# A change to a kernel

A Trainium2 kernel in raw Bass. Each change is traced through the code before it is run; then its result is given, and at the end why.

## The inputs

The reference program's inputs, by name, type and shape:

~~~text
x: float32 [32, 64, 128, 128]
L0_conv_W_Q: float32 [8, 64, 8]
L0_conv_W_K: float32 [8, 64, 8]
L0_conv_W_V: float32 [8, 64, 8]
L0_conv_W_O: float32 [64, 64]
L0_conv_ffn1_w: float32 [64, 64]
L0_conv_ffn1_b: float32 [64]
L0_conv_ffn2_w: float32 [64, 64]
L0_conv_ffn2_b: float32 [64]
L0_conv_g1: float32 [64]
L0_conv_b1: float32 [64]
L0_conv_g2: float32 [64]
L0_conv_b2: float32 [64]
L1_conv_norm1_g: float32 [64]
L1_conv_norm1_b: float32 [64]
L1_conv_fgn_l1_w: float32 [32, 128]
L1_conv_fgn_dw_w: float32 [32, 1, 3, 3]
L1_conv_fgn_gc_w: float32 [32, 32]
L1_conv_fgn_gc_b: float32 [32]
L1_conv_fgn_head_w: float32 [1152, 32]
L1_conv_fgn_head_b: float32 [1152]
L1_conv_norm2_g: float32 [64]
L1_conv_norm2_b: float32 [64]
L1_conv_ffn1_w: float32 [128, 64]
L1_conv_ffn_dw_w: float32 [128, 1, 3, 3]
L1_conv_se1_w: float32 [32, 128]
L1_conv_se1_b: float32 [32]
L1_conv_se2_w: float32 [128, 32]
L1_conv_se2_b: float32 [128]
L1_conv_ffn2_w: float32 [64, 128]
L1_conv_ffn2_b: float32 [64]
~~~

## The kernel

This version passes the check below. Parts that the changes do not touch are left out, as marked.

~~~python
from contextlib import ExitStack
import concourse.bass as bass
from concourse import mybir
F32 = mybir.dt.float32
F32R = mybir.dt.float32r
ALU = mybir.AluOpType
ACT = mybir.ActivationFunctionType
X = mybir.AxisListType.X
P = 128
C = 64
H = W = 128
KX = W // 2 + 1
KG = 33
NH, HD = 8, 8
RPC = 4
CH = RPC * W
NCH = (H // 2) // RPC
NY = 32
FG = 32
NQ = 4
QY = H // NQ
KR = 5
NK = KX // KR
FN = KR * QY
T9 = 9
PI = 3.1415925025939941
HALF_PI = 1.5707963267948966
TINY = 1e-30
SET_LN_EXP = 6
SET_SIGMOID = 2
HEAD_W1H2, HEAD_B1, HEAD_B2, HEAD_W1H1, HEAD_W2H1 = 0, FG, FG + 1, 2 * FG, 3 * FG
HEAD_GROUPS = (HEAD_W1H2, HEAD_W1H1, HEAD_W2H1)
VECS = ["g1", "b1", "f1b", "f2b", "g2", "b2", "n1g", "n1b", "n2g", "n2b", "ob", "gcb", "se2b",
        "se1b", "gate_mul", "gate_add", "minus_b2", "eps", "half_pi", "three", "tiny_mag", "tiny", "minus4", "se2b3", "f2c"]
NLOADED = VECS.index("eps")
def build(nc, x, vec, tabs, wqkv, wo, f1t, f2, l1t, dwt, gct, head, head_b, w1t, d9, se1t, se2t, w2t, ones, out):
    n_img = x.shape[0]
    ctx = ExitStack()
    with ctx:
        def sb(name, n, parts=P, dtype=F32):
            return ctx.enter_context(nc.sbuf_tensor(name, [parts, n], dtype))
        def sem(name):
            return ctx.enter_context(nc.semaphore(name))
        TB = sb("tables", 3 * P + 130 + 3 * 256 + P)
        o = [0]
        def tab(n):
            o[0] += n
            return TB[:, o[0] - n:o[0]]
        IDN, CEN, ONE = tab(P), tab(P), tab(P)
        DFTW = tab(130)
        DRE, DIM = tab(256), tab(256)
        ICS = tab(256)
        IFW = tab(P)
        V = sb("vectors", len(VECS))
        WQ = sb("w_qkv", 3 * 2 * C)
        WO = sb("w_o", P)
        W1 = sb("w_ffn1", P)
        W2 = sb("w_ffn2", P)
        LW = sb("w_local", NQ * P)
        DW = sb("w_dw", T9)
        GC = sb("w_gate", P)
        HW = sb("w_head", T9 * P)
        NEGI = sb("neg_identity", P, dtype=F32R)
        CW1 = sb("w_conv1", T9 * P, dtype=F32R)
        CW2 = sb("w_conv2", T9 * P, dtype=F32R)
        PR = sb("parts", T9 * P + 2 * FN + 4 * FN, dtype=F32R)
        SE1 = sb("w_se1", FG)
        SE2 = sb("w_se2", P, FG)
        WF = sb("w_out", 2 * P)
        SM = sb("small", 64)
        XC = sb("x_chan", NCH * CH)
        AR = sb("arena", 35844)
        PS = ctx.enter_context(nc.psum_tensor("ps", [P, 8, 512], F32))
        def vec_of(name, parts=P):
            i = VECS.index(name)
            return V[0:parts, i:i + 1]
        def area(off, n):
            return AR[:, off:off + n]
        XP1 = area(0, 8192)
        o[0] = 8192
        def part(n):
            o[0] += n
            return area(o[0] - n, n)
        PROD = part(RPC * 2 * 512)
        PV = [part(RPC * 2 * 512) for _ in range(2)]
        QS = [part(RPC * 384) for _ in range(2)]
        XN = [part(CH) for _ in range(4)]
        SC, EX, PB, OS, Y0, Y1 = (part(CH) for _ in range(6))
        SQ = [part(CH) for _ in range(3)]
        RS = [part(CH) for _ in range(3)]
        XH = [part(CH) for _ in range(3)]
        XT = part(CH)
        MX, SU, RI = part(C), part(C), part(C)
        AF = area(8192, 2 * KG * P)
        RE, IM, MG, TT = (area(16640 + i * KG * H, KG * H) for i in range(4))
        MPW = H + 2
        MP = area(0, (KX + 2) * MPW)
        LPW = QY + 2
        LP = area(8710, (KX + 2) * LPW)
        AC, UU = area(31200, KX * QY), area(13068, KX * QY)
        LOC = area(16640, NQ * KX * QY)
        HWG = PR[:, 0:T9 * P]
        MXF = [PR[:, T9 * P + i * FN:T9 * P + (i + 1) * FN] for i in range(2)]
        LOCP = [PR[:, T9 * P + (2 + i) * FN:T9 * P + (3 + i) * FN] for i in range(4)]
        FMP = area(24960, KX * H)
        PD = [area(8710 + i * T9 * FN, T9 * FN) for i in range(4)]
        EE = [area(14470, T9 * FN), area(33280, T9 * FN)]
        DEN = [area(15910 + i * FN, FN) for i in range(2)]
        RDN = [area(34720 + i * FN, FN) for i in range(4)]
        LSUM, GMUL = SM[:, 40:45], SM[:, 45:46]
        FM2, FP2 = area(0, KG * H), area(4224, KG * H)
        SN, CO = area(8448, KG * H), area(12672, KG * H)
        ZA, ZB = area(16896, C * P), area(25088, C * P)
        BF = area(0, C * P)
        XPW = W + 2
        XP = area(0, (H + 2) * XPW)
        HID = area(16900, H * W)
        o[0] = 33284
        SQE = part(CH)
        RSE = SQE
        XNE = [part(CH) for _ in range(2)]
        XW = [PR[:, i * 6 * XPW:(i + 1) * 6 * XPW] for i in range(2)]
        UE = [part(CH) for _ in range(2)]
        OB = [area(i * CH, CH) for i in range(4)]
        WS = area(4 * CH, 2 * P)
        SUMH = SM[:, 8:8 + NY]
# ... lines 127 to 129 left out
        WN = area((2 * T9 + 1) * P, P)
# ... lines 131 to 171 left out
        s_probs = sem("s_probs")
        s_dft_w_made = sem("s_dft_w_made")
        s_dft_h_made = sem("s_dft_h_made")
        s_mag_squared = sem("s_mag_squared")
        s_re_copied = sem("s_re_copied")
        s_im_copied = sem("s_im_copied")
        s_re_square = sem("s_re_square")
        s_im_square = sem("s_im_square")
        s_im_square_last = sem("s_im_square_last")
        s_mag_ln = sem("s_mag_ln")
        s_mag = sem("s_mag")
        s_im_abs = sem("s_im_abs")
        s_phase_den_ln = sem("s_phase_den_ln")
        s_im_factor = sem("s_im_factor")
        s_im_factor_last = sem("s_im_factor_last")
        s_phase_den = sem("s_phase_den")
        s_mag_done = sem("s_mag_done")
        s_mag_done_last = sem("s_mag_done_last")
        s_half_tan = sem("s_half_tan")
        s_half_angle = sem("s_half_angle")
        s_phase_den_inv = sem("s_phase_den_inv")
        s_im_sign = sem("s_im_sign")
        s_borders_zeroed = sem("s_borders_zeroed")
        s_phase_done = sem("s_phase_done")
        s_spectrum_padded = sem("s_spectrum_padded")
        s_local_copied = sem("s_local_copied")
        s_local_made = sem("s_local_made")
        s_local_sum = sem("s_local_sum")
        s_gate_logit = sem("s_gate_logit")
        s_dw_taps = sem("s_dw_taps")
        s_local_relu3 = sem("s_local_relu3")
        s_gate = sem("s_gate")
        s_local_swish = sem("s_local_swish")
        s_head_in_part1 = sem("s_head_in_part1")
        s_head_in_made = sem("s_head_in_made")
        s_rows_part1 = sem("s_rows_part1")
        s_rows_made = sem("s_rows_made")
        s_gate_factor = sem("s_gate_factor")
        s_head_part1 = sem("s_head_part1")
        s_head_gated = sem("s_head_gated")
        s_filt_logits = sem("s_filt_logits")
        s_filt_shifted = sem("s_filt_shifted")
        s_filtered = sem("s_filtered")
        s_filt_weighted = sem("s_filt_weighted")
        s_filt_max = sem("s_filt_max")
        s_filt_exp = sem("s_filt_exp")
        s_filt_sum_inv = sem("s_filt_sum_inv")
        s_filt_sum = sem("s_filt_sum")
        s_filt_products = sem("s_filt_products")
        s_filt_ln = sem("s_filt_ln")
        s_im_made = sem("s_im_made")
        s_re_made = sem("s_re_made")
        s_spec_transposed = sem("s_spec_transposed")
        s_idft_h_made = sem("s_idft_h_made")
        s_x2_done = sem("s_x2_done")
# ... lines 227 to 238 left out
        s_hidden_sum = sem("s_hidden_sum")
        s_se1_made = sem("s_se1_made")
        s_se1_relu = sem("s_se1_relu")
        s_se2_made = sem("s_se2_made")
        s_w_out_scaled = sem("s_w_out_scaled")
        s_projected = sem("s_projected")
        s_out_ready = sem("s_out_ready")
        s_conv_relu3 = sem("s_conv_relu3")
        s_ln4 = sem("s_ln4")
        s_rstd4 = sem("s_rstd4")
        s_normed4 = sem("s_normed4")
        s_se2_relu = sem("s_se2_relu")
        s_se_gate = sem("s_se_gate")
        s_weights_zeroed = sem("s_weights_zeroed")
        s_weights_loaded = sem("s_weights_loaded")
        s_weights_made = sem("s_weights_made")
        s_vec_constants = sem("s_vec_constants")
        s_ffn2_folded = sem("s_ffn2_folded")
        s_dft_w_copied = [sem(f"s_dft_w_copied{i}") for i in range(2)]
        s_idft_h_copied = [sem(f"s_idft_h_copied{i}") for i in range(2)]
        s_spec_copied = [sem(f"s_spec_copied{i}") for i in range(2)]
        s_rows_moved = [sem(f"s_rows_moved{i}") for i in range(4)]
        s_written = [sem(f"s_written{i}") for i in range(4)]
        s_x_loaded = [sem(f"s_x_loaded{i}") for i in range(2)]
        s_filtered_moved = [sem(f"s_filtered_moved{i}") for i in range(4)]
        s_local_moved = [sem(f"s_local_moved{i}") for i in range(2)]
        def bank(b, n=512, off=0):
            return PS[:, b, off:off + n]
        lay3 = lambda a, n: a.rearrange("p (a b) -> p a b", b=n)
        def later(n, least=1):
            return not isinstance(n, int) or n >= least
        SUM_FIRST, SUM_THEN = (0, 1), (2, 3)
        QKV_BANK = (2, 3, 0, 2)
        XFIRST = 2
        def a_pe(pe, im, k, u, live):
            qk, _, at, ff, nm, tr = live
            if qk:
                if isinstance(k, int) and k == 0:
                    pe.wait_ge(s_x_loaded[0], (im + 1) * (XFIRST * 32))
                if isinstance(k, int) and k == 2 * XFIRST:
                    pe.wait_ge(s_x_loaded[1], (im + 1) * ((NCH // 2 - XFIRST) * 32))
                if later(k):
                    pe.wait_ge(s_qkv_copied, im * (NCH * RPC) + RPC * k)
                pe.matmul(bank(0), CEN, XC[:, bass.ds(k * CH, CH)], start=True, stop=True).then_inc(s_centred1, 1)
            if ff:
                pe.wait_ge(s_attn_relu, im * NCH + k - 2)
                pe.matmul(bank(5), W1[:, :], Y0, start=True, stop=True).then_inc(s_ffn1_made, 1)
            if qk:
                pe.wait_ge(s_square1, im * NCH + k + 1)
# ... lines 288 to 310 left out
            def sum_values(rows):
                pvv = PV[u % 2].rearrange("p (m r c) -> p r m c", r=RPC, m=NH)
                for r in rows:
                    for m in range(NH // 2):
                        i = pe.matmul(bank(4, W, r * W), pvv[:, r, m], IDN, start=(r == 0 and m == 0),
                                      stop=(r == RPC - 1 and m == NH // 2 - 1), skip_group_check=True)
                return i
# ... lines 318 to 345 left out
            if at:
# ... lines 347 to 350 left out
                pe.matmul(bank(5), IDN, XN[(u - 2) % 4], start=False, stop=True).then_inc(s_attn_projected, 1)
        def rstd(act, im, k, src, dst, var, last_read, ln, done):
            act.wait_ge(var, im * NCH + k + 1)
            if later(k):
                act.wait_ge(last_read, im * NCH + k)
            act.activation(dst, src, ACT.Ln, bias=vec_of("eps")).then_inc(ln, 1)
            act.wait_ge(ln, im * NCH + k + 1)
            act.activation(dst, dst, ACT.Exp, scale=-0.5).then_inc(done, 1)
        def a_act(act, im, k, u, live):
            qk, sm, at, ff, nm, tr = live
# ... lines 361 to 373 left out
            if tr:
                kk = k - 5
                act.wait_ge(s_transposed, im * NCH + kk + 1)
                dst = XP1.rearrange("p (s h c) -> p s h c", s=2, c=C)[:, :, bass.ds(kk * RPC, RPC), :]
                act.activation(dst, bank(5).rearrange("p (r s c) -> p s r c", r=RPC, s=2), ACT.Copy).then_inc(s_pixels_copied, 1)
            if qk:
                act.wait_ge(s_scaled1, im * NCH + k + 1)
                act.activation(XN[u % 4], XH[0], ACT.Identity, bias=vec_of("b1")).then_inc(s_normed1, 1)
            if sm:
                kk = k - 1
                act.wait_ge(s_scores_shifted, im * NCH + kk + 1)
                act.activation(EX, SC, ACT.Exp, scale=HD ** -0.5).then_inc(s_score_exp, 1)
            if ff:
                rstd(act, im, k - 3, bank(1), RS[1], s_var2, s_scaled2, s_ln2, s_rstd2)
            def take_qkv(rows):
                qsv = QS[u % 2].rearrange("p (j r c) -> p r j c", j=3, r=RPC)
                for r in rows:
                    act.wait_ge(s_qkv_made, im * (NCH * RPC) + RPC * k + r + 1)
                    act.activation(qsv[:, r], bank(QKV_BANK[r], 384).rearrange("p (j c) -> p j c", j=3),
                                   ACT.Copy).then_inc(s_qkv_copied, 1)
            if qk:
                if later(k, 2):
# ... lines 396 to 404 left out
            if at:
                act.wait_ge(s_attn_summed, im * NCH + k - 1)
                act.activation(OS, bank(4), ACT.Copy).then_inc(s_attn_copied, 1)
            if ff:
                act.wait_ge(s_centred3, im * NCH + k - 2)
# ... lines 410 to 413 left out
        def a_dve(dve, im, k, u, live):
            qk, sm, _, ff, nm, _ = live
            if sm:
# ... lines 417 to 419 left out
                if later(kk):
                    dve.wait_ge(s_score_exp, im * NCH + kk)
                dve.tensor_reduce(SC, lay3(PROD, HD), X, ALU.add).then_inc(s_scores, 1)
            if qk:
                dve.wait_ge(s_rstd1, im * NCH + k + 1)
# ... lines 425 to 441 left out
            if sm:
                kk = k - 1
                ex = lay3(EX, NH)
                dve.wait_ge(s_score_exp, im * NCH + kk + 1)
                dve.tensor_reduce(SU, ex, X, ALU.add).then_inc(s_exp_sum, 1)
                dve.wait_ge(s_exp_sum, im * NCH + kk + 1)
                dve.reciprocal(RI, SU).then_inc(s_exp_sum_inv, 1)
                dve.wait_ge(s_exp_sum_inv, im * NCH + kk + 1)
                if later(kk):
                    dve.wait_ge(s_pv_products, im * NCH + kk)
                dve.tensor_tensor(lay3(PB, NH), ex, RI.unsqueeze(2).broadcast_to([P, C, NH]), ALU.mult).then_inc(s_probs, 1)
            if ff:
                kk = k - 3
# ... lines 455 to 457 left out
                dve.scalar_tensor_tensor(out=XH[1], in0=bank(6), scalar=vec_of("f2c"), in1=RS[1],
                                         op0=ALU.add, op1=ALU.mult).then_inc(s_scaled2, 1)
                dve.wait_ge(s_scaled2, im * NCH + kk + 1)
                dve.scalar_tensor_tensor(out=XH[1], in0=XH[1], scalar=vec_of("g2"), in1=XC[:, bass.ds(kk * CH, CH)],
                                         op0=ALU.mult, op1=ALU.add).then_inc(s_residual_added, 1)
            if qk:
                q = QS[u % 2].rearrange("p (j g n d) -> p j g n d", j=3, g=2 * RPC, n=NH)
# ... lines 465 to 469 left out
                dve.tensor_tensor(pr, q[:, 0].unsqueeze(3).broadcast_to(shape),
                                  q[:, 1].unsqueeze(2).broadcast_to(shape), ALU.mult).then_inc(s_qk_products, 1)
        def a_pool(pool, im, k, u, live):
            if live[1]:
                kk = k - 1
                pool.wait_ge(s_probs, im * NCH + kk + 1)
                if later(kk, 2):
                    pool.wait_ge(s_attn_summed, im * NCH + kk - 1)
                v = QS[(u - 1) % 2].rearrange("p (j r s m d) -> p j r s m d", j=3, r=RPC, s=2, m=NH)[:, 2]
                pb = PB.rearrange("p (r s n m) -> p r s n m", r=RPC, s=2, n=NH)
# ... lines 480 to 485 left out
                i.then_inc(s_pv_products, 1)
                pool.wait_ge(s_pv_products, im * NCH + kk + 1)
                n = NH // 2 * CH
                pool.tensor_tensor(tile_[:, 0:n], tile_[:, 0:n], tile_[:, n:2 * n], ALU.add).then_inc(s_pv_halved, 1)
        def pipeline(eng, stage, im):
            live = lambda k: tuple(0 <= k - j < NCH for j in range(6))
            for k in range(8):
                stage(eng, im, k, k % 4, live(k))
            with eng.Fori(2, NCH // 4) as k4:
                for u in range(4):
                    stage(eng, im, k4 * 4 + u, u, (True,) * 6)
            for k in range(NCH, NCH + 5):
                stage(eng, im, k, k % 4, live(k))
# ... lines 499 to 501 left out
        ENDS = (NB2 // 2, NB2 - 2, NB2)
        NP = len(ENDS)
        PIECES = [(B2[a][0], sum(n for _, n in B2[a:b])) for a, b in zip((0,) + ENDS, ENDS)]
        af = AF.rearrange("p (r k m) -> p r k m", r=2, k=KG)
        afc = AF.rearrange("p (r k g c) -> p r k g c", r=2, k=KG, g=2)
        def piece(a, p):
            return a[:, PIECES[p][0] * H:(PIECES[p][0] + PIECES[p][1]) * H]
# ... lines 509 to 533 left out
        def b1_evac(eng, im, me, copy):
            for g, (c0, n) in enumerate(B1):
                if g % 2 == me:
                    eng.wait_ge(s_dft_w_made, im * NB1 + g + 1)
                    src = bank(g % 4, n * 130).rearrange("p (c r k) -> p r k c", c=n, r=2)
                    for h in range(2):
                        i = copy(afc[:, :, :, h, c0:c0 + n], src[:, :, 32 * h:32 * h + KG])
                    i.then_inc(s_dft_w_copied[me], 1)
        def b_act(act, im):
            b1_evac(act, im, 0, lambda o_, i_: act.activation(o_, i_, ACT.Copy))
            def power(dst, src, p, expo, bias, ready, ln, done):
                act.wait_ge(ready, im * NP + p + 1)
                act.activation(piece(dst, p), piece(src, p), ACT.Ln, bias=vec_of(bias)).then_inc(ln, 1)
                act.wait_ge(ln, im * NP + p + 1)
                act.activation(piece(dst, p), piece(dst, p), ACT.Exp, scale=expo).then_inc(done, 1)
            def magnitude(p):
                power(MG, MG, p, 0.5, "tiny", s_mag_squared, s_mag_ln, s_mag)
            def absolute(p):
                act.wait_ge(s_mag_squared, im * NP + p + 1)
                act.activation(piece(TT, p), piece(IM, p), ACT.Abs).then_inc(s_im_abs, 1)
            def inverse(p):
                power(TT, TT, p, -1.0, "tiny", s_phase_den, s_phase_den_ln, s_phase_den_inv)
            def re_square(p):
                act.wait_ge(s_re_copied, im * NB2 + ENDS[p])
                act.activation(piece(MG, p), piece(RE, p), ACT.Square).then_inc(s_re_square, 1)
            for g, (k0, n) in enumerate(B2):
                act.wait_ge(s_dft_h_made, im * NB2 + g + 1)
                act.activation(RE[:, k0 * H:(k0 + n) * H], bank(2 * (g % 4), n * H), ACT.Copy).then_inc(s_re_copied, 1)
                if g == ENDS[0] - 1:
                    re_square(0)
# ... lines 564 to 579 left out
            act.activation(piece(MG, 2), piece(MG, 2), ACT.Identity, bias=vec_of("tiny_mag")).then_inc(s_mag_done_last, 1)
            act.wait_ge(s_im_sign, (im + 1) * NP)
            act.activation(piece(IM, 2), piece(IM, 2), ACT.Copy, scale=-4.0).then_inc(s_im_factor_last, 1)
            for p in range(NP):
                act.wait_ge(s_half_tan, im * NP + p + 1)
                act.activation(piece(RE, p), piece(RE, p), ACT.Arctan).then_inc(s_half_angle, 1)
        def b_dve(dve, im):
            b1_evac(dve, im, 1, lambda o_, i_: dve.tensor_copy(o_, i_))
            def sums(p):
                dve.wait_ge(s_re_square, im * NP + p + 1)
                if p < NP - 1:
                    dve.wait_ge(s_im_square, im * (NP - 1) + p + 1)
                else:
                    dve.wait_ge(s_im_square_last, im + 1)
                dve.tensor_tensor(piece(MG, p), piece(MG, p), piece(TT, p), ALU.add).then_inc(s_mag_squared, 1)
            def denominator(p):
                dve.wait_ge(s_im_abs, im * NP + p + 1)
                dve.tensor_scalar(piece(IM, p), piece(IM, p), 0.0, 0.5, ALU.is_ge, ALU.subtract).then_inc(s_im_sign, 1)
                dve.wait_ge(s_mag, im * NP + p + 1)
                dve.tensor_tensor(piece(TT, p), piece(TT, p), piece(MG, p), ALU.add).then_inc(s_phase_den, 1)
            def half_tan(p):
                dve.wait_ge(s_phase_den_inv, im * NP + p + 1)
                dve.scalar_tensor_tensor(out=piece(RE, p), in0=piece(RE, p), scalar=TINY, in1=piece(TT, p),
                                         op0=ALU.add, op1=ALU.mult).then_inc(s_half_tan, 1)
            for g, (k0, n) in enumerate(B2):
                dve.wait_ge(s_dft_h_made, im * NB2 + g + 1)
                dve.tensor_copy(IM[:, k0 * H:(k0 + n) * H], bank(2 * (g % 4) + 1, n * H)).then_inc(s_im_copied, 1)
                if g == ENDS[0]:
                    sums(0)
# ... lines 609 to 618 left out
            dve.wait_ge(s_dft_h_made, (im + 1) * NB2)
            dve.memset(mp[:, 0:KX + 2:KX + 1, :], 0.0).then_inc(s_borders_zeroed, 1)
            dve.memset(mp[:, 1:KX + 1, 0:MPW:MPW - 1], 0.0).then_inc(s_borders_zeroed, 1)
            dve.memset(lp[:, 0:KX + 2:KX + 1, :], 0.0).then_inc(s_borders_zeroed, 1)
            for p in range(NP):
                dve.wait_ge(s_half_angle, im * NP + p + 1)
                if p < NP - 1:
                    dve.wait_ge(s_im_factor, im * (NP - 1) + p + 1)
                else:
                    dve.wait_ge(s_im_factor_last, im + 1)
                dve.scalar_tensor_tensor(out=piece(RE, p), in0=piece(RE, p), scalar=0.5 * HALF_PI, in1=piece(IM, p),
                                         op0=ALU.subtract, op1=ALU.mult).then_inc(s_phase_done, 1)
        def b_pool(pool, im):
            whole = lambda name, p: vec_of(name).broadcast_to([P, PIECES[p][1] * H])
            for p in range(NP - 1):
                pool.wait_ge(s_im_copied, im * NB2 + ENDS[p])
                pool.tensor_tensor(piece(TT, p), piece(IM, p), piece(IM, p), ALU.mult).then_inc(s_im_square, 1)
            for p in range(NP - 1):
                pool.wait_ge(s_phase_den, im * NP + p + 1)
                pool.tensor_tensor(piece(MG, p), piece(MG, p), whole("tiny_mag", p), ALU.add).then_inc(s_mag_done, 1)
                pool.tensor_tensor(piece(IM, p), piece(IM, p), whole("minus4", p), ALU.mult).then_inc(s_im_factor, 1)
        mp = MP.rearrange("p (k y) -> p k y", y=MPW)
        lp = LP.rearrange("p (k y) -> p k y", y=LPW)
        xpv = XP.rearrange("p (r c) -> p r c", c=XPW)
        def b_sync(sp, im):
            sp.wait_ge(s_dft_h_made, (im + 1) * NB2)
            for lo, src in ((0, MG), (C, RE)):
                for p, (k0, n) in enumerate(PIECES):
                    if src is RE:
                        sp.wait_ge(s_phase_done, im * NP + p + 1)
                    elif p < NP - 1:
                        sp.wait_ge(s_mag_done, im * (NP - 1) + p + 1)
                    else:
                        sp.wait_ge(s_mag_done_last, im + 1)
                    v = lay3(src, H)
                    k1 = max(k0, 1)
                    sp.dma_start(mp[lo:lo + C, 1 + k0:1 + k0 + n, 1:1 + H], v[0:C, k0:k0 + n]).then_inc(s_spectrum_padded, 16)
                    sp.dma_start(mp[lo:lo + C, 33 + k1:33 + k0 + n, 1:1 + H], v[C:P, k1:k0 + n]).then_inc(s_spectrum_padded, 16)
        C1R = 13
        NC1 = KX // C1R
        def c_pe(pe, im):
            pe.wait_ge(s_spectrum_padded, (im + 1) * (64 * NP))
            pe.wait_ge(s_borders_zeroed, (im + 1) * 3)
            for g in range(NC1):
                if g >= 2:
                    pe.wait_ge(s_local_copied, im * NC1 + g - 1)
                for q in range(NQ):
                    i = pe.matmul(bank(g % 2, C1R * LPW), LW[:, q * P:(q + 1) * P],
                                  mp[:, 1 + g * C1R:1 + (g + 1) * C1R, q * QY:q * QY + LPW],
                                  start=(q == 0), stop=(q == NQ - 1))
                i.then_inc(s_local_made, 1)
            pe.wait_ge(s_local_sum, im + 1)
            pe.matmul(bank(2, 1), GC[:, :], SM[:, 0:1], start=True, stop=True).then_inc(s_gate_logit, 1)
        CUT = [0] + [C1R * (g + 1) - 1 for g in range(NC1 - 1)] + [KX]
        FIRST = 3
        def cut(a, g):
            return a[:, CUT[g] * QY:CUT[g + 1] * QY]
        def c_act(act, im):
            load_set(act, SET_SIGMOID)
            for g in range(NC1 + 1):
                if g < NC1:
                    act.wait_ge(s_local_made, im * NC1 + g + 1)
                    act.activation(lp[:, 1 + g * C1R:1 + (g + 1) * C1R], lay3(bank(g % 2, C1R * LPW), LPW),
                                   ACT.Copy).then_inc(s_local_copied, 1)
                if g >= 1:
                    act.wait_ge(s_dw_taps, (im * NC1 + g) * T9)
                    act.activation(cut(UU, g - 1), cut(AC, g - 1), ACT.Relu, bias=vec_of("three")).then_inc(s_local_relu3, 1)
            act.wait_ge(s_gate_logit, im + 1)
            act.activation(SM[:, 1:2], bank(2, 1), ACT.Sigmoid, bias=vec_of("gcb"),
                           scale=1.0 / (6 * KX * H)).then_inc(s_gate, 1)
            act.wait_ge(s_gate_factor, im + 1)
            act.activation(HWG, HW[:, :], ACT.Copy, scale=GMUL).then_inc(s_head_part1, 1)
        def c_dve(dve, im):
            dve.wait_ge(s_borders_zeroed, (im + 1) * 3)
            a3 = lay3(AC, QY)
            def swish(g):
                dve.wait_ge(s_local_relu3, im * NC1 + g + 1)
                dve.scalar_tensor_tensor(out=cut(AC, g), in0=cut(UU, g), scalar=6.0, in1=cut(AC, g), op0=ALU.min,
                                         op1=ALU.mult, accum_out=LSUM[:, g:g + 1]).then_inc(s_local_swish, 1)
            for g in range(NC1):
                dve.wait_ge(s_local_copied, im * NC1 + g + 1)
                k0, k1 = CUT[g], CUT[g + 1]
                for t in range(T9):
                    src = lp[:, k0 + t % 3:k1 + t % 3, t // 3:t // 3 + QY]
                    w = DW[:, t:t + 1]
                    if t == 0:
                        dve.tensor_scalar(a3[:, k0:k1], src, w, None, ALU.mult).then_inc(s_dw_taps, 1)
                    else:
                        dve.wait_ge(s_dw_taps, (im * NC1 + g) * T9 + t)
                        dve.scalar_tensor_tensor(out=a3[:, k0:k1], in0=src, scalar=w, in1=a3[:, k0:k1], op0=ALU.mult,
                                                 op1=ALU.add).then_inc(s_dw_taps, 1)
                if g >= 1:
                    swish(g - 1)
            swish(NC1 - 1)
            dve.wait_ge(s_local_swish, (im + 1) * NC1)
            dve.tensor_reduce(SM[:, 0:1], LSUM, X, ALU.add).then_inc(s_local_sum, 1)
            dve.wait_ge(s_gate, im + 1)
            dve.tensor_scalar(GMUL, SM[:, 1:2], vec_of("gate_mul"), vec_of("gate_add"), ALU.mult,
                              ALU.add).then_inc(s_gate_factor, 1)
            dve.wait_ge(s_head_part1, im + 1)
            r = slice(HEAD_W2H1, HEAD_W2H1 + FG)
            dve.scalar_tensor_tensor(out=HWG[r], in0=HW[r, :], scalar=SM[r, 45:46], in1=HWG[r],
                                     op0=ALU.mult, op1=ALU.subtract).then_inc(s_head_gated, 1)
        MOVES = (3 * NQ * 16 + 16, 3 * NQ * 16)
        def c_sync(sp, im):
            loc = LOC.rearrange("p (q k) -> p q k", q=NQ)
            for half, (g0, g1) in enumerate(((0, FIRST), (FIRST, NC1))):
                sp.wait_ge(s_local_swish, im * NC1 + g1)
                cols = slice(CUT[g0] * QY, CUT[g1] * QY)
                for q in range(NQ):
                    for row in HEAD_GROUPS:
                        sp.dma_start(loc[row:row + FG, q, cols],
                                     AC[q * FG:(q + 1) * FG, cols]).then_inc(s_local_moved[half], 16)
                if half == 0:
                    sp.dma_start(LOC[HEAD_B1:HEAD_B2 + 1, :], ones).then_inc(s_local_moved[0], 16)
        NF = NQ * NK
        def at(n_g, n_q, lag, full):
            if not full and not 0 <= n_g * NQ + n_q - lag < NF:
                return None
            g, q = n_g + (n_q - lag) // NQ, (n_q - lag) % NQ
            return g, q, g * NQ + q
        def logits(q):
            return PS[:, 3 * (q % 2):3 * (q % 2) + 3, 0:3 * FN].rearrange("p b (t n) -> p b t n", t=3)
        def head_in(g, q):
            return LOC.rearrange("p (q k) -> p q k", q=NQ)[:, q, bass.ds(g * FN, FN)]
        def d_pe(pe, im, g0, q0, full):
            if now := at(g0, q0, 1, full):
                _, q, n = now
# ... lines 747 to 770 left out
        def d_dve(dve, im, g0, q0, full):
# ... lines 772 to 785 left out
            if last := at(g0, q0, 2, full):
                _, q, n = last
                dve.wait_ge(s_filt_exp, im * NF + n + 1)
                if later(n, 2):
                    dve.wait_ge(s_filt_sum_inv, im * NF + n - 1)
                dve.tensor_reduce(DEN[q % 2], EE[q % 2].rearrange("p (t n) -> p n t", t=T9), X, ALU.add).then_inc(s_filt_sum, 1)
            if old := at(g0, q0, 4, full):
                g, q, n = old
                dve.wait_ge(s_filt_weighted, im * NF + n + 1)
                dve.wait_ge(s_filt_sum_inv, im * NF + n + 1)
                dst = lay3(FMP, H)[:, bass.ds(g * KR, KR), q * QY:(q + 1) * QY]
                dve.tensor_tensor(dst, lay3(bank(6 + q % 2, FN), QY), lay3(RDN[q], QY), ALU.mult).then_inc(s_filtered, 1)
        def d_act(act, im, g0, q0, full):
            if nxt := at(g0, q0, 0, full):
# ... lines 800 to 802 left out
                if later(n, 4):
                    act.wait_ge(s_filt_logits, im * NF + n - 3)
                act.activation(LOCP[q], head_in(g, q), ACT.Copy).then_inc(s_head_in_part1, 1)
            if now := at(g0, q0, 1, full):
                _, q, n = now
# ... lines 808 to 813 left out
            if last := at(g0, q0, 2, full):
# ... lines 815 to 819 left out
                act.wait_ge(s_filt_ln, im * NF + n + 1)
                act.activation(RDN[q], RDN[q], ACT.Exp, scale=-1.0).then_inc(s_filt_sum_inv, 1)
        def d_pool(pool, im, g0, q0, full):
            if now := at(g0, q0, 1, full):
                g, q, n = now
                pool.wait_ge(s_filt_exp, im * NF + n + 1)
                if later(n, 4):
                    pool.wait_ge(s_filt_weighted, im * NF + n - 3)
                for i in range(3):
                    e = EE[q % 2].rearrange("p (i j k y) -> p i j k y", i=3, j=3, k=KR)[:, i]
# ... lines 830 to 834 left out
        def filter_loop(eng, stage, im):
            for g in range(2):
                for q in range(NQ):
                    stage(eng, im, g, q, False)
            with eng.Fori(2, NK) as g:
                for q in range(NQ):
                    stage(eng, im, g, q, True)
            for q in range(4):
                stage(eng, im, NK, q, False)
        TG = [(0, 1)] + [(k, min(4, 32 - k)) for k in range(1, 32, 4)] + [(32, 1)]
        NT = 2 * len(TG)
        za, zb = (a.rearrange("p (c k) -> p c k", k=P) for a in (ZA, ZB))
        bfc = BF.rearrange("p (h s c) -> p s h c", h=H // 2, s=2)
        def dve_turn(n):
            return (n ^ 1) + 1
        HALVES = ((0, 17), (17, KG))
        def half(a, p):
            return a[:, HALVES[p][0] * H:HALVES[p][1] * H]
        def e_sync(sp, im):
            sp.wait_ge(s_filtered, (im + 1) * NF)
            f = lay3(FMP, H)
            for i, (src, dst) in enumerate(((f[C:P], FP2), (f[0:C], FM2))):
                for p, (k0, k1) in enumerate(HALVES):
                    for g in range(2):
                        sp.dma_start(lay3(dst, H)[g * C:(g + 1) * C, k0:k1],
                                     src[:, 32 * g + k0:32 * g + k1]).then_inc(s_filtered_moved[2 * i + p], 16)
        def e_pe(pe, im):
            n = 0
# ... lines 863 to 888 left out
            for k in range(NCH):
# ... lines 890 to 895 left out
                i.then_inc(s_idft_w_made, 1)
        def e_zcopy(im, me, eng, n, real, k0, m, emit):
            src = bank(n % 4, m * P).rearrange("p (t g c) -> p g c t", t=m, g=2)
            first = (real and me == 0) or (not real and me == 1)
# ... lines 900 to 909 left out
        def e_act(act, im):
# ... lines 911 to 913 left out
            for p in range(2):
                act.activation(half(CO, p), half(FP2, p), ACT.Abs).then_inc(s_angle_abs, 1)
                act.wait_ge(s_angle_abs, im * 2 + p + 1)
                act.activation(half(CO, p), half(CO, p), ACT.Sin, bias=vec_of("half_pi"), scale=-1.0).then_inc(s_cos_made, 1)
            n = 0
            for real in (False, True):
# ... lines 920 to 959 left out
        def convs(k):
            if isinstance(k, int):
                first = [(max(2 * k - 7, 0), k - 3)] if 3 <= k <= NCH + 3 else []
                second = [(2 * k - 6, k + 13)] if 4 <= k <= NCH + 2 else []
                return first, second
            return [(k * 2 - 7, k - 3)], [(k * 2 - 6, k + 13)]
        def first_bank(m, u):
            return 0 if isinstance(m, int) and m == 0 else (2 * u - 7) % 4
        def f_pe(pe, im):
            def conv(m, mu, y):
                if later(m, 4):
                    pe.wait_ge(s_hidden_done, im * NY + m - 3)
                pe.wait_ge(s_rows_made, im * NY + m + 1)
                for t in range(T9):
                    src = lay3(XW[mu % 2], XPW)[:, t // 3:t // 3 + 4, t % 3:t % 3 + W]
                    for w in (CW2, CW1):
                        i = pe.matmul(bank(2 + mu % 4), w[:, t * P:(t + 1) * P], src,
                                      start=(t == 0 and w is CW2), stop=(t == T9 - 1 and w is CW1))
                i.then_inc(s_conv_made, 1)
# ... lines 979 to 1005 left out
            def project(k, u):
                for h in range(2):
                    i = pe.matmul(bank(2 + u), WS[:, h * P:(h + 1) * P], HID[:, bass.ds(k * CH + h * (H * W // 2), CH)],
                                  start=(h == 0), stop=(h == 1))
                i.then_inc(s_projected, 1)
# ... lines 1011 to 1016 left out
        def f_act(act, im):
            def relu3(m, mu):
                act.wait_ge(s_conv_made, im * NY + m + 1)
                if later(m, 2):
                    act.wait_ge(s_hidden_done, im * NY + m - 1)
                act.activation(UE[mu % 2], bank(2 + mu % 4), ACT.Relu, bias=vec_of("three")).then_inc(s_conv_relu3, 1)
            def part1(m, mu, y):
                if later(m, 2):
                    act.wait_ge(s_conv_made, im * NY + m - 1)
                act.activation(lay3(XW[mu % 2], XPW), xpv[:, bass.ds(y * 4, 6), :], ACT.Copy).then_inc(s_rows_part1, 1)
            def moved(k, u, rnd):
                r = rnd - 1 if u < 1 else rnd
                act.wait_ge(s_rows_moved[(u - 1) % 4], (im * (NCH // 4) + r + 1) * 64)
            def step(k, u, rnd):
# ... lines 1031 to 1040 left out
                if norm:
                    act.wait_ge(s_var4, im * NCH + k + 1)
                    act.activation(RSE, bank(1), ACT.Ln, bias=vec_of("eps")).then_inc(s_ln4, 1)
                    act.wait_ge(s_ln4, im * NCH + k + 1)
                    act.activation(RSE, RSE, ACT.Exp, scale=-0.5).then_inc(s_rstd4, 1)
                    act.wait_ge(s_scaled4, im * NCH + k + 1)
                    act.activation(XNE[u % 2], XNE[u % 2], ACT.Identity, bias=vec_of("n2b")).then_inc(s_normed4, 1)
# ... lines 1048 to 1064 left out
            act.activation(SM[0:FG, 3:4], bank(6, 1)[0:FG], ACT.Relu, bias=vec_of("se1b", FG),
                           scale=1.0 / (6 * H * W)).then_inc(s_se1_relu, 1)
            act.wait_ge(s_se2_made, im + 1)
            act.activation(SM[:, 4:5], bank(6, 1, 8), ACT.Relu, bias=vec_of("se2b3")).then_inc(s_se2_relu, 1)
        def f_dve(dve, im):
            def swish(m, mu, y):
                dve.wait_ge(s_conv_relu3, im * NY + m + 1)
                dve.scalar_tensor_tensor(out=HID[:, bass.ds(y * CH, CH)], in0=UE[mu % 2], scalar=6.0,
                                         in1=bank(2 + mu % 4), op0=ALU.min, op1=ALU.mult,
                                         accum_out=SM[:, bass.ds(m + 8, 1)]).then_inc(s_hidden_done, 1)
            def part2(m, mu, y):
                hi = slice(C, P)
                dve.wait_ge(s_rows_part1, im * NY + m + 1)
                rows = lay3(XW[mu % 2], XPW)[hi]
                dve.tensor_tensor(rows, xpv[hi, bass.ds(y * 4, 6), :], rows, ALU.subtract).then_inc(s_rows_made, 1)
# ... lines 1080 to 1105 left out
            dve.wait_ge(s_hidden_done, (im + 1) * NY)
            dve.tensor_reduce(SM[:, 2:3], SUMH, X, ALU.add).then_inc(s_hidden_sum, 1)
            dve.wait_ge(s_se2_relu, im + 1)
            dve.tensor_scalar(SM[:, 5:6], SM[:, 4:5], 6.0, 1.0 / 36, ALU.min, ALU.mult).then_inc(s_se_gate, 1)
            dve.wait_ge(s_se_gate, im + 1)
            dve.tensor_scalar(WS, WF[:, :], SM[:, 5:6], None, ALU.mult).then_inc(s_w_out_scaled, 1)
            def add_out(k, u, j=0):
                dve.wait_ge(s_projected, im * NCH + k + 1)
                if not isinstance(k, int):
                    dve.wait_ge(s_written[u], (im * (NCH // 4) + j) * 32)
                dve.scalar_tensor_tensor(out=OB[u], in0=bank(2 + u), scalar=vec_of("ob"),
                                         in1=XC[:, bass.ds(k * CH, CH)], op0=ALU.add, op1=ALU.add).then_inc(s_out_ready, 1)
            for k in range(4):
                add_out(k, k)
# ... lines 1120 to 1122 left out
        def f_sync(sp, im, more):
            with sp.Fori(0, NCH // 4) as k4:
                for u in range(4):
# ... lines 1126 to 1128 left out
                    for h in range(2):
                        for to in range(2):
                            sp.dma_start(xpv[to * C:(to + 1) * C, bass.ds(k * RPC + h * (H // 2) + 1, RPC), 1:1 + W],
                                         lay3(XNE[u % 2][h * C:(h + 1) * C], W)).then_inc(s_rows_moved[u], 16)
            xo = out.rearrange("b c (s h) w -> b s c (h w)", s=2)
            def store(k, u):
                sp.wait_ge(s_out_ready, im * NCH + k + 1)
                for h in range(2):
                    sp.dma_start(xo[bass.ds(im, 1), h, :, bass.ds(k * CH, CH)].squeeze(0),
                                 OB[u][h * C:(h + 1) * C]).then_inc(s_written[u], 16)
# ... lines 1139 to 1155 left out
        def x_load(sp, im, j, group):
            for h in range(2):
                sp.dma_start(XC[h * C:(h + 1) * C, bass.ds(j * 2 * CH, 2 * CH)],
                             xi[bass.ds(im, 1), h, :, bass.ds(j * 2 * CH, 2 * CH)].squeeze(0)).then_inc(s_x_loaded[group], 16)
        def load_set(act, n):
            tables[0] += 1
            act.add_instruction(mybir.InstLoadActFuncSet(
                name=f"I-{900000 + tables[0]}", act_func_set_id=n, engine=mybir.EngineType.Activation,
                ins=[], outs=[]))
# ... lines 1165 to 1189 left out
        N_W = len(list(weight_loads())) * 16
        block = ctx.enter_context(nc.Block())
        @block.sync
        def _(sp):
            sp.wait_ge(s_weights_zeroed, 8)
            for dst, src in weight_loads():
                sp.dma_start(dst, src).then_inc(s_weights_loaded, 16)
            sp.wait_ge(s_weights_made, 9)
            for j in range(XFIRST):
                x_load(sp, 0, j, 0)
            with sp.Fori(XFIRST, NCH // 2) as j:
                x_load(sp, 0, j, 1)
            def image(im, more):
                b_sync(sp, im)
                c_sync(sp, im)
                e_sync(sp, im)
                f_sync(sp, im, more)
            if n_img > 1:
                with sp.Fori(0, n_img - 1) as im:
                    image(im, True)
            image(n_img - 1, False)
            for u in range(4):
                sp.wait_ge(s_written[u], n_img * NCH * 8)
        @block.gpsimd
        def _(pool):
            for t in (WQ, WO, W1, LW, WF, HW, GC):
                pool.memset(t[:, :], 0.0).then_inc(s_weights_zeroed, 1)
            pool.memset(WN, 0.0).then_inc(s_weights_zeroed, 1)
            for i, v in enumerate((1e-5, HALF_PI, 3.0, 1e-8, TINY, -4.0)):
                pool.memset(V[:, NLOADED + i:NLOADED + i + 1], v).then_inc(s_vec_constants, 1)
            with pool.Fori(0, n_img) as im:
                pipeline(pool, a_pool, im)
                b_pool(pool, im)
                filter_loop(pool, d_pool, im)
        @block.tensor
        def _(pe):
            pe.wait_ge(s_weights_loaded, N_W)
            pe.matmul(bank(0, P), WN, CEN, start=True, stop=True)
            pe.matmul(bank(0, 1, P), CEN, vec_of("f2b"), start=True, stop=True).then_inc(s_ffn2_folded, 1)
            pe.wait_ge(s_weights_made, 9)
            with pe.Fori(0, n_img) as im:
                pipeline(pe, a_pe, im)
                b_pe(pe, im)
                c_pe(pe, im)
                pe.wait_ge(s_head_gated, im + 1)
                filter_loop(pe, d_pe, im)
                e_pe(pe, im)
                f_pe(pe, im)
        @block.scalar
        def _(act):
            act.wait_ge(s_weights_loaded, N_W)
            act.wait_ge(s_vec_constants, 6)
            act.wait_ge(s_weights_made, 9)
            with act.Fori(0, n_img) as im:
                load_set(act, SET_LN_EXP)
                pipeline(act, a_act, im)
                b_act(act, im)
                c_act(act, im)
                load_set(act, SET_LN_EXP)
                act.wait_ge(s_local_moved[0], (im + 1) * MOVES[0])
                filter_loop(act, d_act, im)
                e_act(act, im)
                load_set(act, SET_LN_EXP)
                f_act(act, im)
        @block.vector
        def _(dve):
            dve.wait_ge(s_weights_loaded, N_W)
            dve.wait_ge(s_vec_constants, 6)
            taps = lambda a: a.rearrange("p (t k) -> p t k", t=T9)
            dve.tensor_tensor(taps(W9), W1D.unsqueeze(1).broadcast_to([P, T9, P]), taps(D9), ALU.mult).then_inc(s_weights_made, 1)
            dve.wait_ge(s_weights_made, 1)
            dve.tensor_copy(CW1[:, :], W9).then_inc(s_weights_made, 1)
            dve.wait_ge(s_weights_made, 2)
            dve.tensor_tensor(CW2[:, :], W9, CW1[:, :], ALU.subtract).then_inc(s_weights_made, 1)
            dve.tensor_scalar(vec_of("se2b3"), vec_of("se2b"), 3.0, None, ALU.add).then_inc(s_weights_made, 1)
            dve.tensor_scalar(NEGI[:, :], IDN, -1.0, None, ALU.mult).then_inc(s_weights_made, 1)
            r = slice(HEAD_B1, HEAD_B1 + FG)
            dve.tensor_copy(PR[r, 0:T9 * P], HW[r, :]).then_inc(s_weights_made, 1)
            dve.wait_ge(s_weights_made, 5 + 1)
            dve.scalar_tensor_tensor(out=HW[r, :], in0=PR[r, 0:T9 * P], scalar=vec_of("minus_b2")[r], in1=HW[r, :],
                                     op0=ALU.mult, op1=ALU.add).then_inc(s_weights_made, 1)
            dve.wait_ge(s_ffn2_folded, 1)
            dve.tensor_copy(W2[:, :], bank(0, P)).then_inc(s_weights_made, 1)
            dve.tensor_copy(vec_of("f2c"), bank(0, 1, P)).then_inc(s_weights_made, 1)
            with dve.Fori(0, n_img) as im:
                pipeline(dve, a_dve, im)
                b_dve(dve, im)
                c_dve(dve, im)
                dve.wait_ge(s_local_moved[0], (im + 1) * MOVES[0])
                filter_loop(dve, d_dve, im)
                e_dve(dve, im)
                f_dve(dve, im)
# ... lines 1282 to 1286 left out
    def trig(a, b, f):
        m = np.outer(a, b) % P
        t = f(2 * np.pi * np.arange(P) / P)
        t[np.abs(t) < 1e-12] = 0
        return t[m]
    cw, sw = trig(n, k, np.cos), trig(n, k, np.sin)
    ch, sh = trig(n, n, np.cos), trig(n, n, np.sin)
    mult = np.where((k == 0) | (k == KX - 1), 1.0, 2.0)[:, None]
# ... lines 1295 to 1297 left out
def kernel(**inputs):
# ... lines 1299 to 1304 left out
    twice = lambda v: np.tile(v, 2)
    def head_rows(v):
        rows = np.zeros(P, v.dtype)
        for row in HEAD_GROUPS:
            rows[row:row + FG] = v
        return rows
# ... lines 1311 to 1314 left out
    vec = np.stack([twice(l0("g1")), twice(l0("b1")), twice(l0("ffn1_b")), twice(l0("ffn2_b")), twice(l0("g2")),
                    twice(l0("b2")), twice(l1("norm1_g")), twice(l1("norm1_b")), twice(l1("norm2_g")),
                    twice(l1("norm2_b")), twice(l1("ffn2_b")), head_rows(l1("fgn_gc_b")), l1("se2_b"),
                    np.tile(l1("se1_b"), NQ), head_rows(np.full(FG, 1 / 6, np.float32)), bias_rows, minus_b2], 1)
# ... lines 1319 to 1340 left out
    args = [nc.dram_tensor(k, v.shape, mybir.dt.from_np(v.dtype), kind="ExternalInput").ap() for k, v in arrays.items()]
    out = nc.dram_tensor("out_dram", a["x"].shape, F32, kind="ExternalOutput").ap()
# ... lines 1343 to 1346 left out
~~~

## The check

Each version is built for the chip and then run in the instruction-level simulator with its race detector on. The run must end, and the outputs must be finite and agree with the reference within bounds. A version can fail by a data race, a semaphore race, a deadlock, NaN or inf, wrong values, a read of memory that it has not written, or a refusal by the build. The simulator fills memory that was never written with NaN and refuses most reads of bytes that still belong to an earlier tile.

## Change 1, to the kernel above

~~~diff
--- before.py
+++ after.py
@@ -97,6 +97,7 @@
         MP = area(0, (KX + 2) * MPW)
         LPW = QY + 2
         LP = area(8710, (KX + 2) * LPW)
+        AT = [[area(o_ + 448 * i, 448) for i in range(3)] for o_ in (10988, 15148)]
         AC, UU = area(31200, KX * QY), area(13068, KX * QY)
         LOC = area(16640, NQ * KX * QY)
         HWG = PR[:, 0:T9 * P]
@@ -193,12 +194,14 @@
         s_im_sign = sem("s_im_sign")
         s_borders_zeroed = sem("s_borders_zeroed")
         s_phase_done = sem("s_phase_done")
-        s_spectrum_padded = sem("s_spectrum_padded")
         s_local_copied = sem("s_local_copied")
         s_local_made = sem("s_local_made")
         s_local_sum = sem("s_local_sum")
         s_gate_logit = sem("s_gate_logit")
         s_dw_taps = sem("s_dw_taps")
+        s_act_taps = sem("s_act_taps")
+        s_taps_paired = sem("s_taps_paired")
+        s_taps_summed = sem("s_taps_summed")
         s_local_relu3 = sem("s_local_relu3")
         s_gate = sem("s_gate")
         s_local_swish = sem("s_local_swish")
@@ -260,6 +263,7 @@
         s_rows_moved = [sem(f"s_rows_moved{i}") for i in range(4)]
         s_written = [sem(f"s_written{i}") for i in range(4)]
         s_x_loaded = [sem(f"s_x_loaded{i}") for i in range(2)]
+        s_spectrum_padded = [sem(f"s_spectrum_padded{i}") for i in range(3)]
         s_filtered_moved = [sem(f"s_filtered_moved{i}") for i in range(4)]
         s_local_moved = [sem(f"s_local_moved{i}") for i in range(2)]
         def bank(b, n=512, off=0):
@@ -652,14 +656,15 @@
                         sp.wait_ge(s_mag_done_last, im + 1)
                     v = lay3(src, H)
                     k1 = max(k0, 1)
-                    sp.dma_start(mp[lo:lo + C, 1 + k0:1 + k0 + n, 1:1 + H], v[0:C, k0:k0 + n]).then_inc(s_spectrum_padded, 16)
-                    sp.dma_start(mp[lo:lo + C, 33 + k1:33 + k0 + n, 1:1 + H], v[C:P, k1:k0 + n]).then_inc(s_spectrum_padded, 16)
+                    sp.dma_start(mp[lo:lo + C, 1 + k0:1 + k0 + n, 1:1 + H], v[0:C, k0:k0 + n]).then_inc(s_spectrum_padded[p], 16)
+                    sp.dma_start(mp[lo:lo + C, 33 + k1:33 + k0 + n, 1:1 + H], v[C:P, k1:k0 + n]).then_inc(s_spectrum_padded[p], 16)
         C1R = 13
         NC1 = KX // C1R
         def c_pe(pe, im):
-            pe.wait_ge(s_spectrum_padded, (im + 1) * (64 * NP))
             pe.wait_ge(s_borders_zeroed, (im + 1) * 3)
             for g in range(NC1):
+                if g < NP:
+                    pe.wait_ge(s_spectrum_padded[g], (im + 1) * 64)
                 if g >= 2:
                     pe.wait_ge(s_local_copied, im * NC1 + g - 1)
                 for q in range(NQ):
@@ -673,15 +678,32 @@
         FIRST = 3
         def cut(a, g):
             return a[:, CUT[g] * QY:CUT[g + 1] * QY]
+        HELPED = (6, 7, 8)
+        N_DVE = T9 - len(HELPED)
+        def dw_src(g, t):
+            return lp[:, CUT[g] + t % 3:CUT[g + 1] + t % 3, t // 3:t // 3 + QY]
+        def dw_count(im, g, n=None):
+            each = T9 + (NC1 - 1) * N_DVE
+            if g == 0:
+                return im * each + (T9 if n is None else n)
+            return im * each + T9 + (g - 1) * N_DVE + (N_DVE if n is None else n)
         def c_act(act, im):
             load_set(act, SET_SIGMOID)
+            a_taps = lambda a, g: a[:, 0:(CUT[g + 1] - CUT[g]) * QY]
             for g in range(NC1 + 1):
                 if g < NC1:
                     act.wait_ge(s_local_made, im * NC1 + g + 1)
                     act.activation(lp[:, 1 + g * C1R:1 + (g + 1) * C1R], lay3(bank(g % 2, C1R * LPW), LPW),
                                    ACT.Copy).then_inc(s_local_copied, 1)
+                if 1 <= g < NC1:
+                    if g >= 3:
+                        act.wait_ge(s_dw_taps, dw_count(im, g - 2))
+                    act.wait_ge(s_local_copied, im * NC1 + g + 1)
+                    for j, t in enumerate(HELPED):
+                        i = act.activation(lay3(a_taps(AT[g % 2][j], g), QY), dw_src(g, t), ACT.Copy, scale=DW[:, t:t + 1])
+                    i.then_inc(s_act_taps, 1)
                 if g >= 1:
-                    act.wait_ge(s_dw_taps, (im * NC1 + g) * T9)
+                    act.wait_ge(s_dw_taps, dw_count(im, g - 1))
                     act.activation(cut(UU, g - 1), cut(AC, g - 1), ACT.Relu, bias=vec_of("three")).then_inc(s_local_relu3, 1)
             act.wait_ge(s_gate_logit, im + 1)
             act.activation(SM[:, 1:2], bank(2, 1), ACT.Sigmoid, bias=vec_of("gcb"),
@@ -697,16 +719,20 @@
                                          op1=ALU.mult, accum_out=LSUM[:, g:g + 1]).then_inc(s_local_swish, 1)
             for g in range(NC1):
                 dve.wait_ge(s_local_copied, im * NC1 + g + 1)
-                k0, k1 = CUT[g], CUT[g + 1]
-                for t in range(T9):
-                    src = lp[:, k0 + t % 3:k1 + t % 3, t // 3:t // 3 + QY]
+                out_ = a3[:, CUT[g]:CUT[g + 1]]
+                for t in range(T9 if g == 0 else N_DVE):
                     w = DW[:, t:t + 1]
+                    if t == 0 and g == 0:
+                        dve.tensor_scalar(out_, dw_src(g, t), w, None, ALU.mult).then_inc(s_dw_taps, 1)
+                        continue
                     if t == 0:
-                        dve.tensor_scalar(a3[:, k0:k1], src, w, None, ALU.mult).then_inc(s_dw_taps, 1)
+                        dve.wait_ge(s_taps_summed, im * (NC1 - 1) + g)
+                        acc = lay3(AT[g % 2][0][:, 0:(CUT[g + 1] - CUT[g]) * QY], QY)
                     else:
-                        dve.wait_ge(s_dw_taps, (im * NC1 + g) * T9 + t)
-                        dve.scalar_tensor_tensor(out=a3[:, k0:k1], in0=src, scalar=w, in1=a3[:, k0:k1], op0=ALU.mult,
-                                                 op1=ALU.add).then_inc(s_dw_taps, 1)
+                        dve.wait_ge(s_dw_taps, dw_count(im, g, t))
+                        acc = out_
+                    dve.scalar_tensor_tensor(out=out_, in0=dw_src(g, t), scalar=w, in1=acc, op0=ALU.mult,
+                                             op1=ALU.add).then_inc(s_dw_taps, 1)
                 if g >= 1:
                     swish(g - 1)
             swish(NC1 - 1)
@@ -719,6 +745,14 @@
             r = slice(HEAD_W2H1, HEAD_W2H1 + FG)
             dve.scalar_tensor_tensor(out=HWG[r], in0=HW[r, :], scalar=SM[r, 45:46], in1=HWG[r],
                                      op0=ALU.mult, op1=ALU.subtract).then_inc(s_head_gated, 1)
+        def c_pool(pool, im):
+            for g in range(1, NC1):
+                pool.wait_ge(s_act_taps, im * (NC1 - 1) + g)
+                n = (CUT[g + 1] - CUT[g]) * QY
+                a, b, c = (t[:, 0:n] for t in AT[g % 2])
+                pool.tensor_tensor(a, a, b, ALU.add).then_inc(s_taps_paired, 1)
+                pool.wait_ge(s_taps_paired, im * (NC1 - 1) + g)
+                pool.tensor_tensor(a, a, c, ALU.add).then_inc(s_taps_summed, 1)
         MOVES = (3 * NQ * 16 + 16, 3 * NQ * 16)
         def c_sync(sp, im):
             loc = LOC.rearrange("p (q k) -> p q k", q=NQ)
@@ -1220,6 +1254,7 @@
             with pool.Fori(0, n_img) as im:
                 pipeline(pool, a_pool, im)
                 b_pool(pool, im)
+                c_pool(pool, im)
                 filter_loop(pool, d_pool, im)
         @block.tensor
         def _(pe):
~~~

### Trace

1. Hunks in order.
 - `AT`: two sets of three 448-column slots in the arena, at 10988 and 15148.
 - Semaphores: `s_spectrum_padded` becomes a list of three. New ones are `s_act_taps`, `s_taps_paired` and `s_taps_summed`.
 - `b_sync`: each piece's four DMAs increment `s_spectrum_padded[p]`.
 - `c_pe`: the single wait for all pieces becomes one wait per `g < NP`.
 - `HELPED`, `N_DVE`, `dw_src`, `dw_count`: new helpers.
 - `c_act`: three scaled copies into `AT[g % 2]` for g = 1..4, and new counts for the Relu wait.
 - `c_dve`: nine taps at g = 0, six after that, tap 0 adding from `AT[g % 2][0]`.
 - `c_pool`: two adds per g, called between `b_pool` and the filter loop.

2. Space and sizes. `CUT` = [0, 12, 25, 38, 51, 65], so the cuts hold 384, 416, 416, 416 and 448 columns, and 448 fits every slot. LP is 8710 + 67·34 = 10988, exactly where `AT[0]` begins; `AT[0]` ends at 12332. UU covers 13068..15148; `AT[1]` covers 15148..16492, below LOC at 16640. No overlap with MP, LP, UU, LOC or AC (31200..33280).

3. What else lives at the AT bytes? AF (8192..16640) holds the first DFT's result and is read by PE in `b_pe`. ACT writes AT only after `s_local_made`, which PE produces after all of `b_pe`; the PE reads that feed `s_dft_h_made` also precede the `s_borders_zeroed` that PE waits on. Afterwards PD[0..3] (8710..14470), EE[0] (14470..15910) and DEN (15910..16230) reuse the bytes. Their first producer chain is logits on PE, after `pe.wait_ge(s_head_gated, im + 1)`. That comes from DVE after all swishes, hence after every DVE read of AT, and DVE had waited on `s_taps_summed` for every g, which covers Pool. Closed.

4. Does `c_pe` start before its rows exist? `PIECES` depends on B2, whose lines are left out. KG = 33 and a group fits one bank (n ≤ 4). With groups of four from 0, NB2 = 9, ENDS = (4, 7, 9), pieces (0,16), (16,12), (28,5). The DMAs put piece 0 at k 0..15 and 33..47, piece 1 at 16..27 and 48..59, piece 2 at 28..32 and 60..64. g = 0 reads k 0..12, piece 0; g = 1 reads 13..25, pieces 0 and 1; g = 2 reads 26..38 with all three waited; g = 3 and 4 likewise. Groups of three give ends 15, 27, 33, which also suffice. A layout starting with a group of one would give 13 and 25 and fail for k = 25; that cannot be excluded from the printed lines.

5. Count per piece: MG two DMAs plus RE two DMAs, 64 per image, wait `(im + 1) * 64`. The wait is for the full total of all DMAs in flight on that semaphore, so a partial completion cannot satisfy it. The next image's DMAs are issued after `s_dft_h_made` of that image, which PE makes after this wait. No semaphore race.

6. What did the removed wait also protect?
 - PSUM banks 0 and 1: still read by `RE` and `IM` evacuation? `s_spectrum_padded[0]` includes the RE piece, needing `s_phase_done`, which follows all IM copies on DVE and `s_half_angle`. The Arctans follow all RE copies on ACT, whose queue is strict FIFO by the Trainium skill's PSUM page. Closed.
 - RE bytes: LOC's DMAs overwrite 16640..24960. `c_sync` first waits for swish 3, which needs `s_local_copied` 3, hence PE's g = 2 and `s_spectrum_padded[2]`. All reads of RE and IM are then over. Closed.
 - AC overlays TT only; DVE's last read of TT, `half_tan`, precedes the `s_half_angle` it waited on.
 - PE reading MP rows 1..13 or 14..26 while later pieces land at rows 17 up or 29 up, and 49 up or 61 up: disjoint from what is in flight.

7. ACT taps. For g = 1 the source rows run from 12 up to 26, and ACT has copied rows 1..26; it waits `s_local_copied` at im·5 + 2, its own increment. For g = 4 rows go to 66, the zero border: ACT's `s_local_made` follows PE's wait on `s_borders_zeroed` 3. The copies use `ACT.Copy` with a [P,1] `scale`, the form of ScalarE's per-partition scale pointer, and SBUF operands; Copy is in every table set. Only the third copy increments; strict FIFO and completion-attached increments cover the other two.

8. Reuse of AT. g = 1 uses set 1, g = 2 set 0, g = 3 set 1 after `dw_count(im, 1)`, g = 4 set 0 after `dw_count(im, 2)`. DVE taps of g = 1 complete only after `s_taps_summed` 1, so Pool's reads and writes are over too. Closed.

9. Counts. `each` = 9 + 4·6 = 33. Image 0: g = 0 ends at 9, g = 1 at 15, g = 2 at 21, g = 4 at 33. DVE g = 1, t = 1 waits 9 + 1 = 10, tap 0's increment; g = 4, t = 5 waits 9 + 18 + 5 = 32, right. Image 1, g = 0, t = 1 waits 34, right. Relu waits 9, 15, 21, 27, 33. `s_act_taps`, `s_taps_paired` and `s_taps_summed` count im·4 + g, one per g.

10. Is there a cycle? ACT at g: copy g, taps g, then Relu g−1. DVE at g: tap 0 needs Pool g, which needs ACT taps g, which need at most DVE taps g−2. Swish g−1 comes after DVE's taps g and needs Relu g−1, which needs only taps g−1. PE at g = 2 needs copy 0. g = 3: ACT waits taps of g = 1, already fed by ACT's iteration 1. Nothing waits forward.

11. Pool: `a = a + b`, wait `s_taps_paired`, `a = a + c`. SBUF only, fp32, same partitions, and the wait covers the core-to-core warning. Values: taps 6, 7, 8 are summed by ACT and Pool and taps 0..5 by DVE, each once; only rounding differs. Slots hold n columns written before read, the same n on all engines.

12. DVE's other accesses: ACT's write of `lp` rows from 13g + 1 against DVE's reads of cut g−1 up to row 13g are disjoint. Semaphores rise by five. Other uses of the renamed semaphore in left-out lines cannot be seen.

13. Weighing: no fault follows from printed lines. The riskiest new access is PE's early read of MP at g = 1, closed by `pe.wait_ge(s_spectrum_padded[g], (im + 1) * 64)` for g = 0 and 1 provided B2's second piece ends at 26 or more; next is ACT's refill of `AT[1]`, closed by `act.wait_ge(s_dw_taps, dw_count(im, g - 2))`. The forecast is a pass.

Verdict before the run: it passes the check (chance of passing: 88 in 100).

### Result

The version passed the check.

## Why change 1 passed

A near version failed with a data race:

~~~text
RaceCondition: Single-core race (core 0)
READ(arena) without proper synchronization with prior op WRITE(arena) which is Activation instruction #392, but this READ is only synchronized with Activation instructions through #390.
Prior Instruction I-5213 : ACT Activation wait:S[s_local_made]>=R[Activation_tmp_5210] out=[dt.float32@arena_set+8744:[[35844, 128], [1, 442]]] in=[dt.float32@ps_set:[[4096, 128], [1, 442]], 0, 1, 0] func=ActivationFunctionType.Copy  update:S[s_local_copied]++1
[cut]
~~~

From that version to this one:

~~~diff
--- before.py
+++ after.py
@@ -699,4 +699,5 @@
                     if g >= 3:
                         act.wait_ge(s_dw_taps, dw_count(im, g - 2))
+                    act.wait_ge(s_local_copied, im * NC1 + g + 1)
                     for j, t in enumerate(HELPED):
                         i = act.activation(lay3(a_taps(AT[g % 2][j], g), QY), dw_src(g, t), ACT.Copy, scale=DW[:, t:t + 1])
~~~

The easiest place to break was ScalarE reading its own fresh output. In `c_act` at g = 1, `dw_src` takes rows 12 to 26 of `lp`. Rows 12 and 13 come from the copy of g = 0, which writes rows 1 to 13, and rows 14 to 26 from the copy of g = 1. `act.wait_ge(s_local_copied, im * NC1 + g + 1)` asks for im·5 + 2, so both copies have completed.

The near version lacks only that line. Its message names the writer: a Copy into arena offset 8744, which is 8710 + 34, so row 1 of `lp`, 442 columns or 13 rows, updating `s_local_copied`. That is the copy of g = 0. The READ was ordered only through #390, and the writer is #392. The cut message does not show the reader; it is likely the first helped tap of g = 1. The `s_local_made` waits order PE before ACT, but not ACT's helped taps after its own copies of g−1 and g.

The deciding rule, that queue order does not order a read after a write on one engine, comes from the message. The Trainium skill's VectorE page reports the same on trn2 for VectorE, and for a ScalarE accumulator output read as the next `scale`. This exact ScalarE tensor case on the chip: not run.

The trace in hindsight. The forecast was right. Step 7 decided it: it gives rows 12 to 26, the copied rows 1 to 26 and the wait at im·5 + 2, which the near version's failure shows to be needed. Step 13 ranks PE's early read of `mp` and the refill of `AT[1]` as riskiest and leaves this access out of its ranking, though step 7 had closed it. Step 4 rested on B2, which is left out; the pass settles for the simulator that PE's read at g = 1 is covered, so a second piece ending at 25 is ruled out. Step 12's doubt about other uses of the renamed semaphore is settled too.

To carry over. When a change makes ScalarE read a tile that ScalarE itself has just written, look for a wait on the writer's completion count that covers every row read, including rows from the previous group's copy.
